# A change to a kernel

A Trainium2 kernel in raw Bass. Each change is traced through the code before it is run; then its result is given, and at the end why.

## The inputs

From the reference program:

~~~python
kernel_name = 'mk_seq_preln_d2_jaxref_r8_a40d96'
~~~

The reference program's inputs, by name, type and shape:

~~~text
L0_attn_x: float32 [4, 1024, 128]
L0_attn_Wq: float32 [128, 144]
L0_attn_bq: float32 [144]
L0_attn_Wk: float32 [128, 128]
L0_attn_bk: float32 [128]
L0_attn_Wv: float32 [128, 128]
L0_attn_bv: float32 [128]
L0_attn_Wo: float32 [128, 128]
L0_attn_bo: float32 [128]
L0_attn_qn_w: float32 [8]
L0_attn_kn_w: float32 [8]
L0_ffn_wf: float32 [128, 128]
L0_ffn_uf: float32 [128, 128]
L0_ffn_bf: float32 [128]
L0_ffn_wi: float32 [128, 128]
L0_ffn_ui: float32 [128, 128]
L0_ffn_bi: float32 [128]
L0_ffn_wc: float32 [128, 128]
L0_ffn_uc: float32 [128, 128]
L0_ffn_bc: float32 [128]
L0_ffn_wo: float32 [128, 128]
L0_ffn_uo: float32 [128, 128]
L0_ffn_bo: float32 [128]
L0_ffn_in_c: float32 [128]
L1_attn_Wq: float32 [128, 128]
L1_attn_Wk: float32 [128, 128]
L1_attn_Wv: float32 [128, 128]
L1_attn_Wo: float32 [128, 128]
L1_attn_fmq_w: float32 [16, 16]
L1_attn_fmq_b: float32 [16]
L1_attn_fmk_w: float32 [16, 16]
L1_attn_fmk_b: float32 [16]
L1_attn_rms_w: float32 [16]
L1_ffn_Wg: float32 [128, 8]
L1_ffn_W1: float32 [8, 128, 512]
L1_ffn_b1: float32 [8, 512]
L1_ffn_W2: float32 [8, 512, 128]
L1_ffn_b2: float32 [8, 128]
~~~

## The kernel

This version passes the check below. Parts that the changes do not touch are left out, as marked.

~~~python
import itertools
import math
from contextlib import ExitStack
import concourse.bass as bass
from concourse import mybir
F32 = mybir.dt.float32
BF16 = mybir.dt.bfloat16
I32 = mybir.dt.int32
F22 = mybir.dt.float32r
HIGH_BITS = -4096
ALU = mybir.AluOpType
ACT = mybir.ActivationFunctionType
AX_X = mybir.AxisListType.X
AX_XY = mybir.AxisListType.XY
P = 128
D = 128
# ... lines 17 to 41 left out
E, F = 8, 512
FT = F // P
# ... lines 44 to 62 left out
class Steps:
    def __init__(self, eng, sem, base, per):
        self.eng, self.sem, self.base, self.per, self.n = eng, sem, base, per, 0
    def go(self, ins):
        self.n += 1
        ins.then_inc(self.sem, 1)
    def wait(self):
        self.eng.wait_ge(self.sem, self.base + self.n)
    def did(self, ins):
        self.go(ins)
# ... lines 73 to 76 left out
MT = 256
NTL = 2 * NT * P // MT + E - 1
XG = 4
# ... lines 80 to 82 left out
UT = 2 * HT
# ... lines 84 to 116 left out
        for job, bank in jobs:
# ... lines 118 to 124 left out
        bank, n = place[job]
# ... lines 126 to 135 left out
def layernorm(v, s, out, x, st, w, ready):
# ... lines 137 to 150 left out
    for u in range(HT):
        ins = v.tensor_scalar(out[:, u], x[:, u], w[:, 6, u:u + 1], w[:, 5, u:u + 1], ALU.subtract, ALU.mult)
    ins.then_inc(ready, 1)
def build(nc, x, w_qkvg, b_qkvg, qn_w, kn_w, w_o0, b_o0, w_gates, u_gates, b_gates, w_h, u_h, b_h, c_in,
          w_q1, w_k1, w_v1, w_o1, fm_q, fm_k, fb_q, fb_k, rms_w, w_g, w_1, b_1, w_2, b_2, consts, out):
    with ExitStack() as ctx:
        def sb(name, shape, dt=F32):
            return ctx.enter_context(nc.sbuf_tensor(name, shape, dt))
        def sem(name):
            return ctx.enter_context(nc.semaphore(name))
# ... lines 161 to 163 left out
        yrows = nc.dram_tensor("yrows", (2 * NT * P + NTL * MT, D), F32, kind="Internal").ap()
# ... lines 165 to 172 left out
        before = const_sb[:, 5 * P:5 * P + E * E].rearrange("p (e f) -> p e f", e=E)
        sign_col = const_sb[:, 5 * P + E * E:NCONST]
        work = sb("work", [P, 7, HT])
        pad = sb("pad", [P, MT // P, ROW])
# ... lines 177 to 192 left out
        ps = ctx.enter_context(nc.psum_tensor("ps", [P, 8, 512], F32))
        S = ps[:, 0:4, :].rearrange("p (s j) q -> p s j q", s=2)
# ... lines 195 to 197 left out
        full = [sem(f"bank{i}_full") for i in range(8)]
        free = [sem(f"bank{i}_free") for i in range(8)]
# ... lines 200 to 203 left out
        for name, b0, b1, has_front, has_att, has_post in PHASES[1:-1]:
            jobs = [job for _, job in side_jobs(has_front, has_att, has_post) if job[1:] != "_state"]
            banks.phase(name, 2 * b0, 2 * (b1 - b0), [(job, SIDE + SIDE_BANK[job]) for job in jobs])
# ... lines 207 to 213 left out
        for job, u, a in ORDER:
            if job[0] == "A":
                late += [(f"{job}.{u}.{a}.{j}", k) for j, k in enumerate(next(pair))]
            elif job not in ("ln2", "ln3", "rms", "top2"):
                late.append((f"{job}.{u}.{a}", next(turns)))
        for i in range(NTL):
            late += [(f"xT.{i}", 6 + i % 2), (f"up0.{i}", 2 * (i % 2)), (f"up2.{i}", 2 * (i % 2) + 1), (f"dn.{i}", 4 + i % 2)]
        banks.phase("late", 0, 1, late)
        s_const = sem("s_const"); x_first = sem("x_first"); x_rest = sem("x_rest"); s_prep = sem("s_prep"); s_prep_pe = sem("s_prep_pe")
        s_zero = sem("s_zero"); s_pool = sem("s_pool")
        front_steps = sem("front_steps"); post_steps = sem("post_steps"); att_steps = sem("att_steps")
        xn_ready = sem("xn_ready"); qkn_ready = sem("qkn_ready"); x1n_ready = sem("x1n_ready")
        split_ready = sem("split_ready"); split_stored = sem("split_stored"); gate_exp = sem("gate_exp")
        loaded = [sem("loaded0"), sem("loaded1")]
        v_staged = [sem("v_staged0"), sem("v_staged1")]
        scores_ready = sem("scores_ready"); probs_ready = sem("probs_ready"); probs_used = sem("probs_used")
        o_copied = sem("o_copied"); c_ready = sem("c_ready")
        w_loaded = sem("w_loaded"); l1_steps = sem("l1_steps")
# ... lines 232 to 238 stand in the diff
        stored = sem("stored"); pad_ready = sem("pad_ready"); homes = sem("homes"); filled = sem("filled")
        FRONT_STEPS = LN_STEPS + 3 + RSQRT_STEPS + 1 + 2 + 2
        LEAD_STEPS = 2 * (FRONT_STEPS - 1)
        POST_STEPS = 1 + LN_STEPS + 1 + 2
        CONST_LOADS = 11
        LATE_LOADS = 13
        ones_loaded = sem("ones_loaded"); shift_ready = sem("shift_ready"); shift_loaded = sem("shift_loaded"); shift_stored = sem("shift_stored")
        max_scores = sem("max_scores"); max_taken = sem("max_taken"); max_turned = sem("max_turned"); shift_steps = sem("shift_steps")
        s_prep2 = sem("s_prep2"); we_loaded = sem("we_loaded"); late_zeros = sem("late_zeros")
        lead_squares = sem("lead_squares")
        with ExitStack() as part:
            def pb(name, shape, dt=F32):
                return part.enter_context(nc.sbuf_tensor(name, shape, dt))
            wqkvg = pb("wqkvg", [D, W0])
            bqkvg = pb("bqkvg", [P, W0])
            qnw = pb("qnw", [P, D])
            kscale = pb("kscale", [P, D])
            wo0 = pb("wo0", [D, D])
# ... lines 257 to 306 left out
            def phases(eng, body):
                for name, b0, b1, has_front, has_att, has_post in PHASES:
# ... lines 309 to 313 left out
                    elif b1 - b0 == 1:
                        with eng.Fori(0, 2) as hp:
                            body(name, b0, hp, has_front, has_att, has_post)
                    else:
                        with eng.Fori(b0, b1) as b:
# ... lines 319 to 321 left out
            def _(sp):
                sp.dma_start(X[:, 0:TB], x[0:N].rearrange("(t p) d -> p t d", p=P)).then_inc(x_first, 16)
                loads = ((wqkvg, w_qkvg), (bqkvg, b_qkvg.partition_broadcast(P)), (qnw, qn_w.partition_broadcast(P)),
                         (kscale, kn_w.partition_broadcast(P)), (const_sb, consts), (wo0, w_o0), (bo0, b_o0.partition_broadcast(P)),
                         (wg3, w_gates), (ug3, u_gates), (bg3, b_gates), (c0, c_in))
                assert len(loads) == CONST_LOADS
                for dst, src in loads:
                    sp.dma_start(dst[:], src).then_inc(s_const, 16)
# ... lines 330 to 333 left out
                for dst, src in late_loads:
                    sp.dma_start(dst[:], src).then_inc(w_loaded, 16)
                sp.dma_start(fb[:, 0:1], fb_q).then_inc(w_loaded, 16)
                sp.dma_start(fb[:, 1:2], fb_k).then_inc(w_loaded, 16)
                def store_splits(b, hp, split=split):
                    sp.wait_ge(split_ready, 2 * b + hp + 1)
                    rows = qk_dram[b, :, :, :, hp * HN:(hp + 1) * HN]
                    sp.dma_start(rows[0, :, 0:2], split[:, 0, 0].unsqueeze(1).to_broadcast([P, 2, HN])).then_inc(split_stored, 16)
# ... lines 342 to 362 left out
                shifted = sp.value_load(shift_flag[0:1, 0:1], min_val=0, max_val=1)
# ... lines 364 to 371 left out
                def fill_rows(n):
                    sp.dma_start(xrows[bass.ds(n * (XROWS // FILLS), XROWS // FILLS), :].rearrange("(r p t) c -> p r (t c)", p=P, t=MT // P),
                                 pad[:].rearrange("p t c -> p (t c)").unsqueeze(1).to_broadcast([P, XROWS // FILLS // MT, MT // P * ROW])).then_inc(filled, 16)
# ... lines 375 to 393 left out
            def _(pool):
# ... lines 395 to 404 left out
                pool.iota(pad[:, :, D:D + 1].rearrange("p t o -> p (t o)"), [[1, MT // P]], base=2 * NT * P, channel_multiplier=MT // P,
                          allow_small_or_imprecise_dtypes=True).then_inc(pad_ready, 1)
                def stage(b, hp, i, phase):
                    if i == 0 and hp == 0:
                        k, n = place(phase, "m3", 2 * b - 1, 1)
                        pool.wait_ge(free[k], n)
# ... lines 411 to 413 left out
                    pool.tensor_copy(V_st[:, i, :, :, 0:HD],
                                     VG[:, bass.ds(b * TB, TB), heads:heads + HG * HD].rearrange("p k (j d) -> p k j d", d=HD)
# ... lines 416 to 428 left out
            def _(v):
                v.memset(row_max[:], 0.0).then_inc(max_taken, 1)
                shifted = None
                def prepare():
# ... lines 433 to 437 left out
                    v.tensor_scalar(C2[:], c0[:].to_broadcast([D, N]), 2.0, None, ALU.mult).then_inc(c_ready, 1)
# ... lines 439 to 443 left out
                    shifted = v.value_load(shift_flag[0:1, 0:1], min_val=0, max_val=1)
                def prepare_late():
# ... lines 446 to 450 left out
                    v.tensor_tensor(fb[:], fb[:], sign_col.to_broadcast([D, 2]), ALU.mult).then_inc(s_prep2, 1)
# ... lines 452 to 456 left out
                class Half:
# ... lines 458 to 462 left out
                    def product(self, job):
                        k, n = place(self.name, job, self.it, self.hp)
                        v.wait_ge(full[k], n)
                        return k
                    def was_read(self, job):
                        k, n = place(self.name, job, self.it, self.hp)
                        v.wait_ge(free[k], n)
                    def norm(self):
                        F = self.front
                        layernorm(v, self.f, F["xn"], X[:, bass.ds(self.TF, HT)], F["st"], F["w"], xn_ready)
                    def x_copy(self):
                        k = self.product("xT")
                        v.tensor_copy(self.front["xnT"], ps[:, k]).then_inc(free[k], 1)
                    def biases(self):
                        for u in range(HT):
                            k = self.product(f"m{u}")
                            v.tensor_tensor(self.front["qk"][:, u], ps[:, k, 0:2 * D], bqkvg[:, 0:2 * D], ALU.add)
                            v.tensor_tensor(VG[:, self.TF + u], ps[:, k, 2 * D:W0], bqkvg[:, 2 * D:W0], ALU.add).then_inc(free[k], 1)
                    def head_norms(self):
# ... lines 482 to 484 left out
                        else:
                            self.was_read("m3")
# ... lines 487 to 491 left out
                        f.did(v.tensor_tensor(heads, heads, rr[:, 3].rearrange("p (u j) -> p u j", j=HG).unsqueeze(2).to_broadcast([P, HT * 2 * NG, HD, HG]), ALU.mult))
                        v.tensor_tensor(qk[:, :, D:], qk[:, :, D:], kscale[:].unsqueeze(1).to_broadcast([P, HT, D]), ALU.mult).then_inc(qkn_ready, 1)
                    def splits(self):
# ... lines 495 to 497 left out
                        for a, job in ((0, "q"), (1, "k")):
                            k = self.product(job)
                            f.did(v.tensor_scalar(split[:, 0, a].bitcast(I32), ps[:, k].bitcast(I32), HIGH_BITS, None, ALU.bitwise_and))
                            v.tensor_tensor(split[:, 1, a], ps[:, k], split[:, 0, a], ALU.subtract).then_inc(free[k], 1)
                        self.was_read("q")
                        self.was_read("k")
                        v.memset(self.front["w"][:, 6], 0.0).then_inc(split_ready, 1)
                    def gates(self):
# ... lines 506 to 508 left out
                        f.go(v.reciprocal(G[:, bass.ds(self.TF, HT)], gexp))
                    def outputs_copy(self):
                        self.q.go(v.tensor_copy(self.post["att"], att[:, bass.ds(self.TP, HT)]))
                    def att_copy(self):
                        k = self.product("attT")
                        v.tensor_copy(self.post["attT"], ps[:, k]).then_inc(free[k], 1)
                    def residual(self):
                        XP = X[:, bass.ds(self.TP, HT)]
                        k = self.product("wo")
                        v.tensor_tensor(XP, ps[:, k].rearrange("p (t d) -> p t d", t=HT), XP, ALU.add).then_inc(free[k], 1)
                        self.was_read("wo")
                        self.q.did(v.tensor_tensor(XP, XP, bo0[:].unsqueeze(1).to_broadcast([P, HT, D]), ALU.add))
                    def norm1(self):
                        A = self.post
                        layernorm(v, self.q, A["x1n"], X[:, bass.ds(self.TP, HT)], A["st"], A["w"], x1n_ready)
                    def x1_copy(self):
                        k = self.product("x1T")
                        v.tensor_copy(xn1T[:, bass.ds(self.TP * P, HN)], ps[:, k]).then_inc(free[k], 1)
                    def recur(self):
                        tg = self.post["tg"]
                        for job in "fig":
                            self.was_read(job)
                        CP = C2[:, bass.ds(self.hp * HN, HN)]
# ... lines 532 to 536 left out
                def body(name, b, hp, has_front, has_att, has_post):
# ... lines 538 to 573 left out
                    def output(unit):
                        qh, g = unit % 2, 2 * hp + unit // 2
                        T4 = bass.ds(b * TB + HT * qh, HT)
                        v.wait_ge(probs_used, it * SLOTS + (unit + 1) * TB)
                        v.tensor_copy(OT[:, qh], O[:, qh]).then_inc(o_copied, 1)
                        k = half.product(f"oT{unit}")
# ... lines 580 to 583 left out
                        a.did(v.tensor_tensor(r[:, 1], r[:, 0], G[:, T4, bass.ds(g * HG, HG)], ALU.mult))
                        a.end()
                        v.tensor_tensor(att[:, T4, bass.ds(g * HG * HD, HG * HD)].rearrange("p t (j d) -> p t j d", d=HD),
                                        oT[:, :, :, 0:HD], r[:, 1].unsqueeze(3).to_broadcast([P, HT, HG, HD]), ALU.mult).then_inc(free[k], 1)
                    def largest_scores(i):
                        with v.If(shifted != 0):
                            with v.Fori(0, HG) as j:
                                with v.Fori(0, TB // 2) as t:
                                    for u in range(2):
                                        n = j * TB + 2 * t + u
                                        v.wait_ge(max_scores, (2 * it + i) * HG * TB + n + 1)
                                        v.tensor_reduce(row_max[:, bass.ds(n, 1)], S[:, u], AX_XY, ALU.max).then_inc(max_taken, 1)
# ... lines 596 to 606 left out
                    for stage in BESIDE:
                        if stage == "output3" and name == "shrink" and hp == 1:
                            half.was_read("oT2")
# ... lines 610 to 627 left out
                    if has_att:
                        half.was_read("oT3")
                phases(v, body)
            @block.scalar
            def _(act):
                act.wait_ge(s_const, 16 * CONST_LOADS)
                act.wait_ge(s_prep, 3)
                def body(name, b, hp, has_front, has_att, has_post):
                    def gates(hp):
                        k, n = place(name, "m3", 2 * b + hp, hp)
                        act.wait_ge(free[k], n)
                        act.activation(buffers(name, hp)[0]["gexp"], VG[:, bass.ds((b + 1) * TB + hp * HT, HT), D:], ACT.Exp, scale=-1.0).then_inc(gate_exp, 1)
                    def tanh(n_gate, job, hp):
# ... lines 641 to 644 left out
                        act.activation(buffers(name, hp)[1]["tg"][:, n_gate], ps[:, k], ACT.Tanh, bias=bg3[:, n_gate:n_gate + 1],
                                       scale=(0.5 if n_gate < 2 else 1.0)).then_inc(free[k], 1)
                    if name == "lead":
                        def copy(job, hp, to):
                            k, n = place(name, job, 0, hp)
                            act.wait_ge(full[k], n)
                            act.activation(to, ps[:, k], ACT.Copy).then_inc(free[k], 1)
                        copy("xT", 0, FRONT["xnT"])
                        copy("xT", 1, FRONT2["xnT"])
                        for n in range(2):
                            F = buffers(name, n)[0]
                            k, m = place(name, "m3", 0, n)
                            act.wait_ge(free[k], m)
                            act.activation(F["sq"], F["qk"], ACT.Square).then_inc(lead_squares, 1)
# ... lines 659 to 682 left out
            def _(pe):
                pe.wait_ge(s_const, 16 * CONST_LOADS)
                shifted = None
                def load_flag():
                    nonlocal shifted
                    pe.wait_ge(s_prep, 5)
                    shifted = pe.value_load(shift_flag[0:1, 0:1], min_val=0, max_val=1)
                class Half:
# ... lines 691 to 693 left out
                    def bank(self, job):
                        k, n = place(self.name, job, self.it, self.hp)
                        if not (isinstance(n, int) and n == 1):
                            pe.wait_ge(free[k], n - 1)
                        return k
                    def transposed(self, job, src):
                        k = self.bank(job)
                        for t in range(HT):
                            mm = pe.transpose(ps[:, k, t * P:(t + 1) * P], src(t), ident)
                        mm.then_inc(full[k], 1)
                    def was_read(self, job):
                        k, n = place(self.name, job, self.it, self.hp)
                        pe.wait_ge(free[k], n)
# ... lines 707 to 709 left out
                    def project(self, u):
                        if u == 0:
                            self.was_read("xT")
# ... lines 713 to 723 left out
                    def project_out(self):
                        self.was_read("attT")
# ... lines 726 to 732 left out
                    def gate_x(self, g):
                        if g == 0:
                            self.was_read("x1T")
                            pe.wait_ge(c_ready, 2 * B - 1 if self.name == "tail" else self.it - 1)
                        k = self.bank("fig"[g])
                        pe.matmul(ps[:, k], wg3[:, g], xn1T[:, bass.ds(((self.b - 1) * 2 + self.hp) * HN, HN)], start=True, stop=False)
                    def gate_c(self, g):
                        k, _ = place(self.name, "fig"[g], self.it, self.hp)
                        pe.matmul(ps[:, k], ug3[:, g], C2[:, bass.ds(self.hp * HN, HN)], start=False, stop=True).then_inc(full[k], 1)
# ... lines 742 to 847 left out
                            if slot < SLOTS - 1:
                                scores(2 * slot + 2)
                            if slot:
                                values(slot - 1)
                        for at, job in beside:
                            if at == slot:
                                side(job)
                        if early and slot == EARLY[0]:
                            last[0].att_transpose()
                        if early and slot == EARLY[1]:
                            last[0].project_out()
                        if has_att and slot < SLOTS - 1:
                            scores(2 * slot + 3)
                    if has_att:
                        values(SLOTS - 1)
                        side("oT3")
                        if early:
                            last[0].x1_transpose()
                phases(pe, body)
# ... lines 867 to 874 stand in the diff
            hT = Kt[:, :, 0].rearrange("p a c f -> p a (c f)")
            xn2 = pb("xn2", [P, 2, HT, D])
            xn2T = pb("xn2T", [D, 2, HN])
            QK = pb("QK", [P, 2, 2, G1, HN])
            Qf, Kf = QK[:, 0], QK[:, 1]
            V1 = pb("V1", [P, 2, HT, H1, VW])
            Am = pb("Am", [P, 2, HG, 2, G1, P])
            state = pb("state", [P, 2, HT - 1, G1 * HG, VW])
            carry = pb("carry", [P, B, G1 * HG, VW])
            oT1 = pb("oT1", [P, 2, 2, G1, P])
            on_raw = pb("on_raw", [P, 2, HT, D])
            sq1 = pb("sq1", [P, 2, HT, D])
            on = sq1
            onT = pb("onT", [D, 2, HN])
            x3T = onT
            xrow = pb("xrow", [P, 2, 2, HT, ROW])
            st8 = pb("st8", [P, UT, 6])
            w8 = pb("w8", [P, 2, 7, UT])
            rr1 = pb("rr1", [P, 4, UT * H1])
# ... lines 894 to 913 left out
            todo = pb("todo", [P, 2, NTL], I32)
            hid = Am[:].rearrange("p a j c g q -> p (a j c g q)").rearrange("p (a f t) -> p a f t", a=4, f=FT)
            yback = QK[:].rearrange("p x a g q -> p (x a g q)").rearrange("p (a k t d) -> p a k t d", a=2, k=2, t=TB)
            w1s = pb("w1s", [D, 2, F])
            w2s = pb("w2s", [P, 2, FT, D])
            b1s = pb("b1s", [P, 2, FT])
            b2s = pb("b2s", [P, 2, D])
            xg = pb("xg", [P, XG, MT // P, ROW])
            xgT = pb("xgT", [D, 2, MT])
            unused = pb("unused", [P, XG, MT // P])
            home_int = pb("home_int", [P, XG, MT // P], I32)
            ysb = pb("ysb", [P, XG, MT // P, D])
            block = part.enter_context(nc.Block())
            def at(job):
                return banks.at("late", job, 0)
            def tiles_of(u):
                b0, hf = UNITS[u]
                return X[:, b0 * TB:(b0 + 2) * TB].rearrange("p (b f t) d -> p b f t d", b=2, f=2)[:, :, hf]
            def wait_full(eng, job):
                k, n = at(job)
                eng.wait_ge(full[k], n)
                return k
            def wait_free(eng, job, before=0):
                k, n = at(job)
                if n > before:
                    eng.wait_ge(free[k], n - before)
# ... lines 940 to 946 stand in the diff
                for i in range(NTL):
                    s = i % XG
                    row = sp.value_load(todo[0:1, 0, i:i + 1], min_val=0, max_val=XROWS - MT)
# ... lines 950 to 955 stand in the diff
                    if b >= 2:
                        sp.wait_ge(y_added, b - 1)
                    for k in range(2):
                        rows = slice(k * NT * P + b * N, k * NT * P + (b + 1) * N)
                        sp.dma_start(yback[:, b % 2, k], yrows[rows].rearrange("(t p) d -> p t d", p=P)).then_inc(y_back[b % 2], 16)
                    if b >= 1:
                        sp.wait_ge(y_added, b)
                        sp.dma_start(out[(b - 1) * N:b * N, :].rearrange("(t p) d -> p t d", p=P), X[:, (b - 1) * TB:b * TB]).then_inc(stored, 16)
                sp.wait_ge(y_added, B)
                sp.dma_start(out[(B - 1) * N:, :].rearrange("(t p) d -> p t d", p=P), X[:, (B - 1) * TB:]).then_inc(stored, 16)
                sp.wait_ge(stored, 16 * B)
            @block.gpsimd
            def _(pool):
                pool.memset(V1[:], 0.0).then_inc(late_zeros, 1)
                pool.memset(state[:], 0.0).then_inc(late_zeros, 1)
                pool.memset(carry[:], 0.0).then_inc(late_zeros, 1)
                pool.memset(xrow[:], 0.0).then_inc(late_zeros, 1)
                pool.memset(every[:], 1.0).then_inc(late_zeros, 1)
                pool.tensor_copy(upto[:], causal).then_inc(late_zeros, 1)
                pool.iota(taken[:], [[CAP, E]], base=-1, channel_multiplier=0, allow_small_or_imprecise_dtypes=True).then_inc(late_zeros, 1)
                pool.iota(round_up[:], [[-CAP, E]], base=MT, channel_multiplier=0, allow_small_or_imprecise_dtypes=True).then_inc(late_zeros, 1)
                pool.iota(steps_of[:], [[1, NTL]], base=0, channel_multiplier=0, allow_small_or_imprecise_dtypes=True).then_inc(late_zeros, 1)
                for u, (b0, hf) in enumerate(UNITS):
# ... lines 979 to 986 left out
                    for a in range(2):
                        pool.tensor_copy(xrow[:, 1, a, :, 0:D], xrow[:, 0, a, :, 0:D]).then_inc(row_marks, 1)
                    pool.wait_ge(row_marks, 3 * (u + 1))
                    pool.wait_ge(idx_ready, u + 1)
                    for k in range(2):
                        for a in range(2):
                            for t in range(HT):
                                pool.indirect_dma_start(xrows[:], bass.IndirectOffsetOnAxis(ap=idx[:, k, a * HT + t:a * HT + t + 1], axis=0),
                                                        xrow[:, k, a, t], None).then_inc(rows_placed, 16)
                for i in range(NTL):
                    s = i % XG
                    home = xg[:, s, :, D:D + 1].rearrange("p t o -> p (t o)")
                    pool.wait_ge(xg_loaded[s], 16 * (i // XG + 1))
                    if i >= XG:
                        pool.wait_ge(y_placed[s], 32 * (i // XG))
                    pool.tensor_scalar(unused[:, s], home, float(2 * NT * P), float(i * MT), ALU.is_ge, ALU.mult).then_inc(homes, 1)
                    pool.wait_ge(homes, 3 * i + 1)
                    pool.tensor_tensor(unused[:, s], home, unused[:, s], ALU.add).then_inc(homes, 1)
# ... lines 1005 to 1011 stand in the diff
            @block.vector
            def _(v):
                s = Steps(v, l1_steps, 0, None)
                def product(job):
                    return wait_full(v, job)
                def was_read(job):
                    wait_free(v, job)
                def inverse_root(w, n):
                    rsqrt(v, s, w[:, 5], w[:, 0], w[:, 1], w[:, 2])
                def statistics(u, w):
                    x = tiles_of(u)
                    for a in range(2):
                        for t in range(HT):
                            s.go(v.bn_stats(st8[:, a * HT + t], x[:, a, t]))
                    s.wait()
                    s.go(v.tensor_tensor(w[:, 0], st8[:, :, 1], st8[:, :, 4], ALU.add))
                    s.go(v.tensor_tensor(w[:, 1], st8[:, :, 1], st8[:, :, 4], ALU.subtract))
                    s.go(v.tensor_tensor(w[:, 2], st8[:, :, 2], st8[:, :, 5], ALU.add))
# ... lines 1030 to 1037 left out
                def normalise(u, w, out, ready):
                    x = tiles_of(u)
                    for t in range(HT):
                        ins = v.tensor_scalar(out(t), x[:, 0, t], w[:, 6, t:t + 1], w[:, 5, t:t + 1], ALU.subtract, ALU.mult)
                    ins.then_inc(ready, 1)
                v.wait_ge(late_zeros, 9)
                for job, u, a in ORDER:
                    tag = f"{job}.{u}.{a}"
                    X4 = tiles_of(u)[:, a] if a is not None else None
                    if job == "hT":
                        k = product(tag)
                        v.tensor_tensor(X4, ps[:, k].rearrange("p (t d) -> p t d", t=HT), X4, ALU.add).then_inc(free[k], 1)
                    elif job == "ln2":
                        was_read(f"hT.{u}.0")
                        was_read(f"hT.{u}.1")
                        statistics(u, w8[:, 0])
                        s.wait()
                        v.memset(st8[:, 0, 0:1], 0.0).then_inc(scale2_ready, 1)
                        normalise(u, w8[:, 0], lambda t: xn2[:, 0, t], xn2_ready)
                    elif job == "S":
                        k = product(tag)
                        b0, hf = UNITS[u]
                        S4 = ps[:, k].rearrange("p (c h d) -> p c h d", c=HT, d=DK)
                        own = blocks.rearrange("p (j w) -> p j w", w=VW)[:, :, 0:DK].unsqueeze(1).to_broadcast([P, G1, HG, DK])
                        for c in range(HT - 1):
                            ins = v.tensor_tensor(state[:, a, c, :, 0:DK].rearrange("p (g j) d -> p g j d", g=G1), S4[:, c].rearrange("p (g j) d -> p g j d", g=G1), own, ALU.mult)
                        if hf == 0:
                            ins = v.tensor_tensor(carry[:, b0 + a, :, 0:DK].rearrange("p (g j) d -> p g j d", g=G1), S4[:, HT - 1].rearrange("p (g j) d -> p g j d", g=G1), own, ALU.mult)
                        ins.then_inc(free[k], 1)
                    elif job[0] == "A":
                        cp, jp = int(job[1]), int(job[2])
                        for j in range(2):
                            k = product(f"{tag}.{j}")
                            v.tensor_tensor(Am[:, cp, 2 * jp + j].rearrange("p c g q -> p (c g) q"), ps[:, k].rearrange("p (m q) -> p m q", q=P),
                                            causal.unsqueeze(1).to_broadcast([P, 2 * G1, P]), ALU.mult).then_inc(free[k], 1)
                    elif job == "rms":
# ... lines 1074 to 1077 left out
                        for half in range(2):
                            v.tensor_tensor(on[:, half].rearrange("p t (h d) -> p (t h) d", d=DK), on_raw[:, half].rearrange("p t (h d) -> p (t h) d", d=DK),
                                            rr1[:, 3, half * HT * H1:(half + 1) * HT * H1].unsqueeze(2).to_broadcast([P, HT * H1, DK]), ALU.mult).then_inc(on_ready, 1)
                    elif job == "wo1":
                        k = product(tag)
                        v.tensor_tensor(X4, ps[:, k].rearrange("p (t d) -> p t d", t=HT), X4, ALU.add).then_inc(free[k], 1)
                    elif job == "ln3":
                        was_read(f"wo1.{u}.0")
                        was_read(f"wo1.{u}.1")
                        statistics(u, w8[:, 1])
                        s.wait()
                        v.memset(st8[:, 0, 0:1], 0.0).then_inc(scale3_ready, 1)
# ... lines 1090 to 1092 left out
                    elif job == "top2":
                        was_read(f"gate.{u}.None")
                        s.did(v.tensor_scalar(sg[:], sg[:], 1.0, None, ALU.add))
                        s.did(v.reciprocal(sg[:], sg[:]))
                        mine = sg[:].unsqueeze(3).to_broadcast([P, UT, E, E])
                        other = sg[:].unsqueeze(2).to_broadcast([P, UT, E, E])
# ... lines 1099 to 1101 left out
                        s.did(v.tensor_tensor(p4[1], p4[1], before.unsqueeze(1).to_broadcast([P, UT, E, E]), ALU.mult))
# ... lines 1103 to 1109 left out
                        s.did(v.tensor_tensor(placed[:], sel[:], sg[:].unsqueeze(1).to_broadcast([P, 2, UT, E]), ALU.mult))
                        s.did(v.tensor_reduce(gate2[:, :, u], placed[:], AX_X, ALU.add))
                    elif job == "pos":
                        k = product(tag)
                        s.did(v.tensor_tensor(place_of[:], ps[:, k, 0:UT * E].rearrange("p (t e) -> p t e", e=E), taken[:].unsqueeze(1).to_broadcast([P, UT, E]), ALU.add))
                        v.tensor_tensor(taken[:], ps[:, k, UT * E:(UT + 1) * E], taken[:], ALU.add).then_inc(free[k], 1)
                        s.did(v.tensor_tensor(placed[:], sel[:], place_of[:].unsqueeze(1).to_broadcast([P, 2, UT, E]), ALU.mult))
                        s.did(v.tensor_reduce(idx_sum[:], placed[:], AX_X, ALU.add))
                        v.tensor_copy(idx[:], idx_sum[:]).then_inc(idx_ready, 1)
                        was_read(tag)
                s.did(v.tensor_tensor(tiles_int[:, 0], taken[:], round_up[:], ALU.add))
                s.did(v.tensor_scalar(tiles_int[:, 1], tiles_int[:, 0], int(math.log2(MT)), None, ALU.logical_shift_right))
                s.did(v.tensor_copy(tiles[:, 0], tiles_int[:, 1]))
                s.did(v.tensor_tensor(ends[:], before, tiles[:, 0].unsqueeze(1).to_broadcast([P, E, E]), ALU.mult))
                s.did(v.tensor_reduce(tiles[:, 1], ends[:], AX_X, ALU.add))
                s.did(v.tensor_tensor(tiles[:, 2], tiles[:, 0], tiles[:, 1], ALU.add))
                s.did(v.tensor_tensor(past[:, 0], tiles[:, 2].unsqueeze(1).to_broadcast([P, NTL, E]), steps_of[:].unsqueeze(2).to_broadcast([P, NTL, E]), ALU.is_le))
                s.go(v.tensor_reduce(at_tile[:, 0], past[:, 0], AX_X, ALU.add))
                s.did(v.tensor_tensor(past[:, 1], past[:, 0], tiles[:, 0].unsqueeze(1).to_broadcast([P, NTL, E]), ALU.mult))
                s.did(v.tensor_reduce(at_tile[:, 1], past[:, 1], AX_X, ALU.add))
                s.go(v.tensor_scalar(at_tile[:, 2], at_tile[:, 0], float(CAP), None, ALU.mult))
                s.go(v.tensor_scalar(todo[:, 1], at_tile[:, 0], float(E - 1), None, ALU.min))
# ... lines 1132 to 1164 stand in the diff
                    v.wait_ge(y_back[b % 2], 32 * (b // 2 + 1))
                    for k in range(2):
                        for t in range(TB):
                            row = X[:, b * TB + t]
                            u = UNITS.index((b - b % 2, t // HT))
                            g = gate2[:, k, u, (b % 2) * HT + t % HT:(b % 2) * HT + t % HT + 1]
                            ins = v.scalar_tensor_tensor(row, yback[:, b % 2, k, t], g, row, ALU.mult, ALU.add)
                            if k == 0:
                                s.go(ins)
                        if k == 0:
                            s.wait()
                    ins.then_inc(y_added, 1)
            @block.scalar
            def _(act):
                act.wait_ge(s_prep2, 8)
                act.wait_ge(late_zeros, 9)
                def copy(tag, to, func=ACT.Copy, **more):
                    k = wait_full(act, tag)
                    act.activation(to, ps[:, k], func, **more).then_inc(free[k], 1)
                for job, u, a in ORDER:
# ... lines 1185 to 1187 left out
                    elif job == "ln2":
                        act.wait_ge(scale2_ready, u + 1)
                        x = tiles_of(u)
                        for t in range(HT):
                            ins = act.activation(xn2[:, 1, t], x[:, 1, t], ACT.Identity, bias=w8[:, 0, 4, HT + t:HT + t + 1], scale=w8[:, 0, 5, HT + t:HT + t + 1])
                        ins.then_inc(xn2_act, 1)
                    elif job == "x2T":
                        copy(tag, xn2T[:, a])
                    elif job[1:2] == "f":
                        n, dst = (0, Qf) if job[0] == "q" else (1, Kf)
                        copy(tag, dst[:, a, int(job[2])], ACT.Exp, bias=fb[:, n:n + 1])
                    elif job == "v":
                        k = wait_full(act, tag)
                        act.activation(V1[:, a, :, :, 0:DK].rearrange("p t h d -> p (t h) d"), ps[:, k].rearrange("p (m d) -> p m d", d=DK), ACT.Copy).then_inc(free[k], 1)
# ... lines 1202 to 1205 left out
                    elif job[:2] == "on" and job[2] in "01":
# ... lines 1207 to 1211 left out
                        act.activation(sq1[:, a, 2 * cp:2 * cp + 2].rearrange("p c (h d) -> p (c h) d", d=DK), got, ACT.Square).then_inc(free[k], 1)
# ... lines 1213 to 1217 left out
                    elif job == "ln3":
# ... lines 1219 to 1222 left out
                        for t in range(HT):
                            ins = act.activation(xrow[:, 0, 1, t, 0:D], x[:, 1, t], ACT.Identity, bias=w8[:, 1, 4, HT + t:HT + t + 1], scale=w8[:, 1, 5, HT + t:HT + t + 1])
                        ins.then_inc(xn3_act, 1)
                    elif job == "x3T":
                        copy(tag, x3T[:, a])
                    elif job == "gate":
                        k = wait_full(act, tag)
                        act.activation(sg[:].rearrange("p t e -> p (t e)"), ps[:, k, 0:UT * E], ACT.Exp, scale=-1.0).then_inc(free[k], 1)
                def turn(i):
                    k = wait_full(act, f"xT.{i}")
                    act.activation(xgT[:, i % 2], ps[:, k, 0:MT], ACT.Copy).then_inc(free[k], 1)
                turn(0)
                for i in range(NTL):
                    if i + 1 < NTL:
                        turn(i + 1)
                    act.wait_ge(w1_copied, i + 1)
                    if i >= 2:
                        wait_full(act, f"dn.{i - 2}")
                    for f in range(FT):
                        k = wait_full(act, f"up{f - f % 2}.{i}")
                        ins = act.activation(hid[:, i % 2, f], ps[:, k, (f % 2) * MT:(f % 2 + 1) * MT], ACT.Gelu_apprx_tanh, bias=b1s[:, i % 2, f:f + 1])
                        if f % 2:
                            ins.then_inc(free[k], 1)
            @block.tensor
            def _(pe):
# ... lines 1248 to 1251 left out
                def was_read(job):
                    wait_free(pe, job)
                def transposed(tag, src):
                    k = bank(tag)
                    for t in range(HT):
                        mm = pe.transpose(ps[:, k, t * P:(t + 1) * P], src(t), ident)
                    mm.then_inc(full[k], 1)
                def by_tile(k, src, w, width=D, first=0):
                    for t in range(HT):
                        mm = pe.matmul(ps[:, k, first + t * width:first + (t + 1) * width], src[:, t * P:(t + 1) * P], w[:], start=True, stop=True)
                    return mm
                for job, u, a in ORDER:
# ... lines 1264 to 1270 left out
                    elif job == "hT":
                        was_read(f"h.{u}.{a}")
# ... lines 1273 to 1276 left out
                    elif job[1:2] == "f":
                        if job == "qf0":
                            was_read(f"x2T.{u}.{a}")
# ... lines 1280 to 1285 left out
                    elif job[:2] == "kt":
                        g = int(job[2])
                        was_read(f"kf{g}.{u}.{a}")
                        transposed(tag, lambda t: Kf[:, a, g, t * P:(t + 1) * P])
                    elif job == "S":
                        for needed in ("v", "kt0", "kt1"):
                            was_read(f"{needed}.{u}.{a}")
                        k = bank(tag)
                        S4 = ps[:, k].rearrange("p (c h d) -> p c h d", c=HT, d=DK)
                        if hf:
                            was_read(f"S.{UNITS.index((b0, 0))}.{a}")
                            pe.matmul(S4[:, 0:HT - 1], ident, carry[:, b0 + a, :, 0:DK].unsqueeze(1).to_broadcast([P, HT - 1, H1, DK]), start=True, stop=False, skip_group_check=True)
                        for c in range(HT - hf):
                            for g in range(G1):
                                n = HT - hf - c
                                mm = pe.matmul(S4[:, c:HT - hf, HG * g:HG * (g + 1)], Kt[:, a, g, c],
                                               V1[:, a, c, HG * g:HG * (g + 1), 0:DK].unsqueeze(1).to_broadcast([P, n, HG, DK]),
                                               start=(not hf and c == 0 and g == 0), stop=True, skip_group_check=True)
                        mm.then_inc(full[k], 1)
                    elif job[0] == "A":
                        cp, jp = int(job[1]), int(job[2])
                        if cp == 0 and jp == 0:
                            for needed in ("qf0", "qf1", "kf0", "kf1"):
                                was_read(f"{needed}.{u}.{a}")
# ... lines 1310 to 1319 left out
                    elif job[0] == "O":
                        cp = int(job[1])
                        k = bank(tag)
                        if cp == 0:
                            was_read(f"S.{u}.{a}")
                            if hf:
                                was_read(f"S.{UNITS.index((b0, 0))}.{a}")
# ... lines 1327 to 1335 left out
                        for jp in range(2):
                            for j in range(2):
                                was_read(f"A{cp}{jp}.{u}.{a}.{j}")
# ... lines 1339 to 1344 left out
                    elif job[:2] == "on" and job[2] in "01":
                        cp = int(job[2])
                        was_read(f"O{cp}.{u}.{a}")
# ... lines 1348 to 1355 left out
                    elif job == "wo1":
                        was_read(f"onT.{u}.{a}")
# ... lines 1358 to 1362 left out
                    elif job == "gate":
                        k = bank(tag)
                        for half in range(2):
                            was_read(f"x3T.{u}.{half}")
                            mm = by_tile(k, x3T[:, half], wg, E, half * HT * E)
                        mm.then_inc(full[k], 1)
                    elif job == "pos":
                        pe.wait_ge(sel_ready, u + 1)
                        k = bank(tag)
                        pe.matmul(ps[:, k, 0:UT * E], upto[:], selb[:].rearrange("p t e -> p (t e)"), start=True, stop=False, skip_group_check=True)
                        for t in range(UT):
                            n = UT - t
                            mm = pe.matmul(ps[:, k, (t + 1) * E:(UT + 1) * E].rearrange("p (n e) -> p n e", e=E), every[:],
                                           selb[:, t].unsqueeze(1).to_broadcast([P, n, E]), start=False, stop=(t == UT - 1), skip_group_check=True)
                        mm.then_inc(full[k], 1)
                def turn(i):
                    pe.wait_ge(xg_loaded[i % XG], 16 * (i // XG + 1))
                    k = bank(f"xT.{i}")
                    for t in range(MT // P):
                        mm = pe.transpose(ps[:, k, t * P:(t + 1) * P], xg[:, i % XG, t, 0:D], ident)
                    mm.then_inc(full[k], 1)
# ... lines 1384 to 1390 stand in the diff
                            mm = pe.matmul(ps[:, k, t * D:(t + 1) * D], hid[:, i % 2, f, t * P:(t + 1) * P], w2s[:, i % 2, f], start=(f == 0), stop=(f == FT - 1))
                    mm.then_inc(full[k], 1)
                turn(0)
                for i in range(NTL):
# ... lines 1395 to 1401 stand in the diff
                        mm = pe.matmul(ps[:, k, (f % 2) * MT:(f % 2 + 1) * MT], w1s[:, i % 2, f * P:(f + 1) * P], xgT[:, i % 2], start=True, stop=True)
                        if f % 2:
                            mm.then_inc(full[k], 1)
                    if i:
                        down(i - 1)
                down(NTL - 1)
def _layout(np, a):
    def diagonal(w):
        o = np.zeros((H1, DK, H1, 2, DK), w.dtype)
        for h in range(H1):
            for sign in range(2):
                o[h, :, h, sign, :] = w.T
        return o.reshape(D, 2 * D)
    def interleaved(w):
        return w.reshape(-1, NG, HG, HD).swapaxes(2, 3).reshape(w.shape)
    wq, bq = a["L0_attn_Wq"], a["L0_attn_bq"]
    consts = np.zeros((P, NCONST), np.float32)
    consts[:, 0:P] = np.eye(P)
    consts[:, P:2 * P] = np.triu(np.ones((P, P)))
# ... lines 1421 to 1424 left out
    return dict(
# ... lines 1426 to 1438 left out
        w_g=a["L1_ffn_Wg"], w_1=a["L1_ffn_W1"].transpose(1, 0, 2), b_1=a["L1_ffn_b1"].reshape(E, FT, P).transpose(2, 0, 1),
        w_2=a["L1_ffn_W2"].reshape(E, FT, P, D).transpose(2, 0, 1, 3), b_2=a["L1_ffn_b2"],
# ... lines 1441 to 1458 left out
~~~

## The check

Each version is built for the chip and then run in the instruction-level simulator with its race detector on. The run must end, and the outputs must be finite and agree with the reference within bounds. A version can fail by a data race, a semaphore race, a deadlock, NaN or inf, wrong values, a read of memory that it has not written, or a refusal by the build. The simulator fills memory that was never written with NaN and refuses most reads of bytes that still belong to an earlier tile. The race detector takes semaphore waits and drains, with what follows from them, as order. Queue order serves between TensorE's matmuls and transposes, except in the row-tile case below; on another engine it does not order a compute instruction's write after an earlier compute instruction's read, whatever the distance. It also counts as data races, when nothing orders them, two engines on one PSUM bank and 32-partition quadrant, reads included; two matmuls from different row tiles of one tiling mode into one bank and quadrant; and two Pool instructions in which different Q7 cores both read or both write the same 16 partitions, the cores being counted from each operand's start partition. A wait on an engine's compute instruction covers its earlier compute instructions. Most reads of SBUF or PSUM bytes last written under another tensor's name are refused, padding included.

## Change 1, to the kernel above

~~~diff
--- before.py
+++ after.py
@@ -232,7 +232,9 @@
         xn2_ready = sem("xn2_ready"); xn2_act = sem("xn2_act"); scale2_ready = sem("scale2_ready"); scale3_ready = sem("scale3_ready")
         on_ready = sem("on_ready"); xn3_ready = sem("xn3_ready"); xn3_act = sem("xn3_act"); squared1 = sem("squared1")
         sel_ready = sem("sel_ready"); idx_ready = sem("idx_ready"); row_marks = sem("row_marks"); rows_placed = sem("rows_placed")
-        todo_ready = sem("todo_ready"); w1_copied = sem("w1_copied"); w2_copied = sem("w2_copied"); y_ready = sem("y_ready"); y_added = sem("y_added")
+        todo_ready = sem("todo_ready"); w1_copied = sem("w1_copied"); w1_in = [sem(f"w1_in{s}") for s in range(2)]
+        w2_in = [sem(f"w2_in{s}") for s in range(2)]
+        y_added = sem("y_added")
         xg_loaded = [sem(f"xg_loaded{s}") for s in range(XG)]
         y_placed = [sem(f"y_placed{s}") for s in range(XG)]
         y_back = [sem(f"y_back{s}") for s in range(2)]
@@ -867,8 +869,6 @@
         with ExitStack() as part:
             def pb(name, shape, dt=F32):
                 return part.enter_context(nc.sbuf_tensor(name, shape, dt))
-            w1 = pb("w1", [D, E, F])
-            w2 = pb("w2", [P, E, FT, D])
             b1 = pb("b1", [P, E, FT])
             b2 = pb("b2", [P, E, D])
             Kt = pb("Kt", [P, 2, G1, HT, P])
@@ -940,7 +940,7 @@
                 return k
             @block.sync
             def _(sp):
-                for dst, src in ((w1[:], w_1), (w2[:], w_2), (b1[:], b_1), (b2[:], b_2.rearrange("e d -> (e d)").partition_broadcast(P).rearrange("p (e d) -> p e d", e=E))):
+                for dst, src in ((b1[:], b_1), (b2[:], b_2.rearrange("e d -> (e d)").partition_broadcast(P).rearrange("p (e d) -> p e d", e=E))):
                     sp.dma_start(dst, src).then_inc(we_loaded, 16)
                 sp.wait_ge(todo_ready, 1)
                 sp.wait_ge(rows_placed, 16 * 2 * NT)
@@ -950,6 +950,13 @@
                     if i >= XG:
                         sp.wait_ge(y_placed[s], 32 * (i // XG))
                     sp.dma_start(xg[:, s], xrows[bass.ds(row, MT), :].rearrange("(t p) c -> p t c", p=P)).then_inc(xg_loaded[s], 16)
+                    e = sp.value_load(todo[0:1, 1, i:i + 1], min_val=0, max_val=E - 1)
+                    if i >= 2:
+                        wait_full(sp, f"up{FT - 2}.{i - 2}")
+                    sp.dma_start(w1s[:, i % 2], w_1[:, bass.ds(e, 1)].rearrange("p o f -> p (o f)")).then_inc(w1_in[i % 2], 16)
+                    if i >= 2:
+                        wait_full(sp, f"dn.{i - 2}")
+                    sp.dma_start(w2s[:, i % 2], w_2[:, bass.ds(e, 1)].rearrange("p o f d -> p (o f) d")).then_inc(w2_in[i % 2], 16)
                 for s in range(XG):
                     sp.wait_ge(y_placed[s], 32 * len(range(s, NTL, XG)))
                 for b in range(B):
@@ -1005,7 +1012,7 @@
                     pool.wait_ge(homes, 3 * i + 2)
                     pool.tensor_copy(home_int[:, s], unused[:, s]).then_inc(homes, 1)
                     pool.wait_ge(homes, 3 * i + 3)
-                    pool.wait_ge(y_ready, i + 1)
+                    wait_free(pool, f"dn.{i}")
                     for t in range(MT // P):
                         pool.indirect_dma_start(yrows[:], bass.IndirectOffsetOnAxis(ap=home_int[:, s, t:t + 1], axis=0),
                                                 ysb[:, s, t], None).then_inc(y_placed[s], 16)
@@ -1132,33 +1139,24 @@
                 s.did(v.tensor_tensor(at_tile[:, 3], steps_of[:], at_tile[:, 1], ALU.subtract))
                 v.scalar_tensor_tensor(todo[:, 0], at_tile[:, 3], float(MT), at_tile[:, 2], ALU.mult, ALU.add).then_inc(todo_ready, 1)
                 v.wait_ge(todo_ready, 1)
-                v.wait_ge(we_loaded, 64)
+                v.wait_ge(we_loaded, 32)
                 def output(i):
                     k = product(f"dn.{i}")
                     if i >= XG:
                         v.wait_ge(y_placed[i % XG], 32 * (i // XG))
-                    for t in range(MT // P):
-                        ins = v.tensor_tensor(ysb[:, i % XG, t], ps[:, k, t * D:(t + 1) * D], b2s[:, i % 2], ALU.add)
-                        if t == 0:
-                            ins.then_inc(free[k], 1)
-                        else:
-                            ins.then_inc(y_ready, 1)
+                    v.tensor_tensor(ysb[:, i % XG], ps[:, k, 0:MT // P * D].rearrange("p (t d) -> p t d", d=D),
+                                    b2s[:, i % 2].unsqueeze(1).to_broadcast([P, MT // P, D]), ALU.add).then_inc(free[k], 1)
                 for i in range(NTL):
                     e = v.value_load(todo[0:1, 1, i:i + 1], min_val=0, max_val=E - 1)
-                    if i >= 2:
-                        product(f"up{FT - 2}.{i - 2}")
-                    v.tensor_copy(w1s[:, i % 2], w1[:, bass.ds(e, 1)].rearrange("p o f -> p (o f)"))
                     if i >= 2:
                         was_read(f"up0.{i - 2}")
                         was_read(f"up{FT - 2}.{i - 2}")
                     v.tensor_copy(b1s[:, i % 2], b1[:, bass.ds(e, 1)].rearrange("p o f -> p (o f)")).then_inc(w1_copied, 1)
                     if i >= 2:
                         output(i - 2)
-                    v.tensor_copy(w2s[:, i % 2], w2[:, bass.ds(e, 1)].rearrange("p o f d -> p (o f) d"))
                     if i >= 2:
-                        v.wait_ge(y_ready, i - 1)
+                        was_read(f"dn.{i - 2}")
                     s.did(v.tensor_copy(b2s[:, i % 2], b2[:, bass.ds(e, 1)].rearrange("p o d -> p (o d)")))
-                    v.memset(st8[:, 0, 0:1], 0.0).then_inc(w2_copied, 1)
                 output(NTL - 2)
                 output(NTL - 1)
                 for b in range(B):
@@ -1384,7 +1382,7 @@
                 def down(i):
                     was_read(f"up0.{i}")
                     was_read(f"up{FT - 2}.{i}")
-                    pe.wait_ge(w2_copied, i + 1)
+                    pe.wait_ge(w2_in[i % 2], 16 * (i // 2 + 1))
                     k = bank(f"dn.{i}")
                     for t in range(MT // P):
                         for f in range(FT):
@@ -1395,7 +1393,7 @@
                     if i + 1 < NTL:
                         turn(i + 1)
                     was_read(f"xT.{i}")
-                    pe.wait_ge(w1_copied, i + 1)
+                    pe.wait_ge(w1_in[i % 2], 16 * (i // 2 + 1))
                     for f in range(FT):
                         if f % 2 == 0:
                             k = bank(f"up{f}.{i}")
~~~

### Trace

1. The hunks, in order.
   - Semaphores: `w2_copied` and `y_ready` go; `w1_in[0..1]` and `w2_in[0..1]` come, a net of two more.
   - SBUF: `w1` (8·512·4 = 16 KiB per partition) and `w2` (8·4·128·4 = 16 KiB) go, so later tensors move to other addresses.
   - SP preload: only `b1` and `b2` remain, two increments of 16 on `we_loaded`.
   - SP tile loop: it loads `e` from `todo[0:1, 1]`, then DMAs `w1s[:, i % 2]` and `w2s[:, i % 2]` from DRAM behind waits on `full`.
   - Pool: `wait_free(pool, f"dn.{i}")` replaces the `y_ready` wait.
   - Vector: `we_loaded` target becomes 32; `output` becomes one instruction; the two weight copies, one wait on `up2` and the memset go; `was_read(f"dn.{i - 2}")` guards `b2s`.
   - PE: `down` waits on `w2_in`, and `up` waits on `w1_in`.

2. Do `e` and its bytes exist when SP loads them? Vector issues `s.go(v.tensor_scalar(todo[:, 1], ...))`, then the `todo[:, 0]` instruction that increments `todo_ready`. SP has already executed `sp.wait_ge(todo_ready, 1)`. That wait covers the earlier Vector write too, and no printed later line writes `todo`.

3. Shapes and sources. `w_1` is `transpose(1, 0, 2)`, giving [D, E, F]; the slice at `e` is [128, 1, 512], flattened to [128, 512], equal to `w1s[:, i % 2]`. `w_2` is [P, E, FT, D]; its slice becomes [128, 4, 128], equal to `w2s[:, i % 2]`. Both are plain F32 copies with partitions outermost and contiguous runs, so SP needs no cast. A register offset on the DRAM side is already used for `xrows`.

4. Is the first read of the weights ordered? At i=0, `up` waits `w1_in[0] >= 16`; at i=1, `w1_in[1] >= 16`; at i=6, `w1_in[0] >= 64`, the fourth load of that slot (0, 2, 4, 6). The `w2_in` targets follow the same count. The Trainium skill's DMA page says that only the full 16 means landed, and that two DMAs in flight sharing a semaphore can fill each other's count. Can loads i-2 and i overlap? The `w1` load of i waits for `up2.{i-2}` full, whose matmuls waited for load i-2. The `w2` load of i waits for `dn.{i-2}` full in the same manner. One DMA per semaphore is in flight.

5. Slot reuse. Tile 2 overwrites `w1s[:, 0]` after `wait_full(sp, "up2.0")`. PE's `up0.0` matmuls precede `up2.0`, and the increment sits on the last matmul; matmuls complete in program order on the skill's TensorE page. All reads of the slot are therefore done. For `w2s[:, 0]` the wait is `dn.0` full, on the last of the eight matmuls of `down(0)`. Tiles 0 and 1 have no earlier reader under this name.

6. Can SP's new waits block the `xg` loads that PE needs? SP order is xg0, w1_0, w2_0, xg1, w1_1, w2_1, xg2, wait `up2.0`, w1_2, wait `dn.0`, w2_2, xg3.
   - PE does turn 0, turn 1, up.0; then turn 2 (xg2 was issued before any wait), up.1, down(0). Now `up2.0` and `dn.0` are full, so xg3 follows and turn 3 at PE trip 2 can run.
   - Middle trip, PE trip 10: turn 11 needs xg11. SP must have passed w2_10, which needs `dn.8`, done at PE trip 9. It also needs `y_placed[3]` to count tile 7.
   - Tile 7: Vector's `output(7)` is in its trip 9, behind `free` of `up0.7` and `up2.7`, which Scalar gives once it has read them. Pool then scatters. None of this needs tile 11.
   - Last trip: w2 of NTL-1 waits for `dn.{NTL-3}`, done at PE trip NTL-2. `down(NTL-1)` then runs, and Vector's two final outputs release Pool. No cycle appears.

7. Scalar still waits `w1_copied >= i + 1` before reading `b1s`. That increment now belongs to the `b1s` copy, which always carried it. The removed Vector wait on `up2.{i-2}` full protected only `w1s`; the remaining `was_read` on `up0` and `up2` says Scalar finished with `b1s[:, i % 2]`.

8. Does `free` of `dn.i` mean all of `ysb` is written? Formerly it came after t=0 only; now the single `tensor_tensor` writes both 128-column halves and increments `free[k]` on completion. One increment per job remains, so the bank counts hold. PE must wait for the preceding `free` before reusing the bank, so increments from other jobs cannot reach n early. Pool waits on a semaphore and does not touch PSUM.

9. Operand check of that instruction: PSUM columns 0 to 255 viewed [128, 2, 128], `b2s` broadcast over 2, output [128, 2, 128]. One tensor input is in PSUM and one in SBUF, F32 throughout, which the skill's PSUM rule permits. Old readers of `ysb` are covered by `y_placed >= 32 * (i // XG)`, two scatters per tile.

10. `b2s`: at trip 2, `output(0)` reads slot 0, then `was_read("dn.0")` waits for that instruction's own completion, then the copy overwrites it. Tiles 0 and 1 need no wait. The copy goes through `s.did`; the tail of `Steps` (lines 73 to 76) is left out, so a wait inside it is not printed. The later `was_read` instructions wait on other engines and do not name this copy. At the end, though, `output(NTL - 1)` reads the slot copied shortly before, and the former code read it with that `s.did` and a memset whose semaphore Vector did not await. Thus no direct Vector wait on the memset has been lost; the order that reached `output` through PE's wait on `w2_copied` and the `dn` full has, so the read now rests on `s.did`.

11. Is `xg` still safe? Reload of i waits for the scatters of i-4. Those follow `free` of `dn.{i-4}`, hence the PE transpose, and follow the Pool reads of `home`.

12. `we_loaded` gets 2·16 = 32 and Vector waits 32, the full sum. The moved tensors keep their visible first writers: DMA for `b1`, `b2`, `xg`, and memsets for `V1`, `state`, `carry`, `xrow`. Space shrinks by 32 KiB. Any use of removed names in left-out lines cannot be seen, nor can register limits for the second `value_load` per tile on SP.

13. Forecast: a pass. The riskiest access is the DMA into a live weight slot; `wait_full(sp, f"up{FT - 2}.{i - 2}")` and `wait_full(sp, f"dn.{i - 2}")` close it, and the trips in step 6 show that they do not starve `xg`. The residual doubt is the unseen register handling and `Steps` lines.

Verdict before the run: it passes the check (chance of passing: 86 in 100).

### Result

The version passed the check. It also gave the right result on a Trainium2 chip.

## Why change 1 passed

A near version failed with a data race:

~~~text
PsumBankConflict: PSUM bank conflict (core 0): PE WRITE(ps) and the earlier DVE READ(ps) both use PSUM bank 5, partitions 0-31, and nothing orders them: the earlier instruction is DVE instruction #1544 and engine PE is only synchronized with DVE instructions through #1543.
Prior Instruction I-11133 : DVE TensorTensor out=[dt.float32@ysb_set+896:[[1024, 128], [1, 128]]] in=[dt.float32@ps_set+2688:[[4096, 128], [1, 128]], dt.float32@b2s_set+128:[[256, 128], [1, 128]]] op=AluOpType.add  update:S[y_ready]++1
[cut]
~~~

From that version to this one:

~~~diff
--- before.py
+++ after.py
@@ -235,5 +235,5 @@
         todo_ready = sem("todo_ready"); w1_copied = sem("w1_copied"); w1_in = [sem(f"w1_in{s}") for s in range(2)]
         w2_in = [sem(f"w2_in{s}") for s in range(2)]
-        y_ready = sem("y_ready"); y_added = sem("y_added")
+        y_added = sem("y_added")
         xg_loaded = [sem(f"xg_loaded{s}") for s in range(XG)]
         y_placed = [sem(f"y_placed{s}") for s in range(XG)]
@@ -1013,5 +1013,5 @@
                     pool.tensor_copy(home_int[:, s], unused[:, s]).then_inc(homes, 1)
                     pool.wait_ge(homes, 3 * i + 3)
-                    pool.wait_ge(y_ready, i + 1)
+                    wait_free(pool, f"dn.{i}")
                     for t in range(MT // P):
                         pool.indirect_dma_start(yrows[:], bass.IndirectOffsetOnAxis(ap=home_int[:, s, t:t + 1], axis=0),
@@ -1145,10 +1145,6 @@
                     if i >= XG:
                         v.wait_ge(y_placed[i % XG], 32 * (i // XG))
-                    for t in range(MT // P):
-                        ins = v.tensor_tensor(ysb[:, i % XG, t], ps[:, k, t * D:(t + 1) * D], b2s[:, i % 2], ALU.add)
-                        if t == 0:
-                            ins.then_inc(free[k], 1)
-                        else:
-                            ins.then_inc(y_ready, 1)
+                    v.tensor_tensor(ysb[:, i % XG], ps[:, k, 0:MT // P * D].rearrange("p (t d) -> p t d", d=D),
+                                    b2s[:, i % 2].unsqueeze(1).to_broadcast([P, MT // P, D]), ALU.add).then_inc(free[k], 1)
                 for i in range(NTL):
                     e = v.value_load(todo[0:1, 1, i:i + 1], min_val=0, max_val=E - 1)
@@ -1160,5 +1156,5 @@
                         output(i - 2)
                     if i >= 2:
-                        v.wait_ge(y_ready, i - 1)
+                        was_read(f"dn.{i - 2}")
                     s.did(v.tensor_copy(b2s[:, i % 2], b2[:, bass.ds(e, 1)].rearrange("p o d -> p (o d)")))
                 output(NTL - 2)
~~~

The weak point is the reuse of the `dn` banks, `4 + i % 2`. In the starting kernel `output` gave `free[k]` at `t == 0` only, yet `down` also waited for `w2_copied`. Vector raised that semaphore in a memset after `v.wait_ge(y_ready, i - 1)`, so PE's write for tile i came after both reads of tile i - 2. Moving the weights to DMA replaces that wait with one on `w2_in`, which does not order PE after Vector's reads of tile i - 2. For most tiles another order remains: `down(i)` follows `turn(i + 2)`, whose `xg` load waited for the scatters of tile i - 2. The last two tiles have no such turn before their `down`.

The near version kept the two instructions. Its message names Vector #1544: `ps_set+2688` is 5·512 + 128, bank 5, the `t = 1` half. `ysb_set+896` is 3·256 + 128, `ysb` slot 3, and its update is `y_ready`. PE knew of Vector only through #1543, likely the `t = 0` add that raised `free[k]`. The PE write is likely that of `dn.{i + 2}`.

Here one `v.tensor_tensor` reads `ps[:, k, 0:MT // P * D]` and carries `.then_inc(free[k], 1)`, so the `free` wait in `bank` covers all 256 columns. The rule comes from the message and the stated check; the Trainium skill's PSUM page gives the same collision hazard, which holds on the chip.

The trace in hindsight. The forecast was right. Step 8 decided it: one instruction, one `free` increment, both halves. It left unsaid that the old `t == 0` increment had been safe, for the last two tiles, through `w2_copied`, and step 13 ranked the weight slots as riskier than the bank that failed in the near version.

Step 10 is false in "The later `was_read` instructions wait on other engines": `was_read(f"dn.{i - 2}")` waits for Vector's own `output(i - 2)`, and so covers the earlier `b2s` copies. It does not reach the last copy before `output(NTL - 1)`; there step 10 rests on the left-out `Steps` lines.

The pass settles the build doubts of steps 12 and 13, removed names and register use, and the simulator's order for `b2s`.

To carry over. When a staging copy is replaced by a DMA, list every order that the copy's semaphore carried for its waiter, including PSUM reads issued before it. Then check that the bank's `free` increment sits on the last read of that bank.
